# Dropping PE waits on ACT and DVE that the PE stream appears to inherit from other waits, in the windowed-attention pipeline

A Trainium2 kernel in raw Bass, reviewed for correctness before it was run.

## The reference

~~~python
import numpy as np
import jax
import jax.numpy as jnp
def _softmax(x, axis=-1):
    return jax.nn.softmax(x, axis=axis)
def _gelu(x):
    return jax.nn.gelu(x, approximate=True)
def _silu(x):
    return jax.nn.silu(x)
def _sigmoid(x):
    return jax.nn.sigmoid(x)
def _layernorm(x, axis=-1, eps=1e-5):
    m = jnp.mean(x, axis=axis, keepdims=True)
    v = jnp.var(x, axis=axis, keepdims=True)
    return (x - m) / jnp.sqrt(v + eps)
def _scatter_add(tgt, idx, src, axis=0):
    return tgt.at[idx].add(src)
def _segment_sum(src, seg, n):
    return jax.ops.segment_sum(src, seg, n)
kernel_name = 'mk_conv_preact_d1_conv_nchw128_cfd58e'
def setup_inputs(seed: int = 0):
    np.random.seed(seed)
    _w = jnp.asarray
    def _rec_inputs():
        import jax
        import jax.numpy as jnp
        _gk = jax.random.key(seed)
        x = -0.0003929 + 0.9999 * jax.random.normal(jax.random.fold_in(_gk, 1), (2, 128, 256, 256), jnp.float32)
        return x
    x = _rec_inputs()
    def _L0_conv_setup():
        import jax, jax.numpy as jnp
        import numpy as np
        BS = 4
        NH = 8
        DH = 32
        DIN = 128
        DOUT = 128
        H = 256
        W = 256
        B = 2
        key = jax.random.key(seed)
        k1, k2, k3 = jax.random.split(key, 3)
        x = jax.random.normal(k1, (B, DIN, H, W), jnp.float32)
        w_in = jax.random.normal(k2, (3 * NH * DH, DIN), jnp.float32) * 0.05
        b_in = jnp.full((3 * NH * DH,), 0.01, jnp.float32)
        w_out = jax.random.normal(k3, (DOUT, NH * DH), jnp.float32) * 0.05
        b_out = jnp.full((DOUT,), 0.01, jnp.float32)
        d = jnp.abs(jnp.arange(4 * BS, dtype=jnp.float32) - 2 * BS) ** 2.0
        vals = 1.0 / 16.0 * (d[:, None] + d[None, :]).reshape(-1)
        pce = jnp.tile(vals[None, :], (NH, 1)).astype(jnp.float32)
        return {'x': x, 'w_in': w_in, 'b_in': b_in, 'w_out': w_out, 'b_out': b_out, 'pce': pce}
    _L0_conv_all = _L0_conv_setup()
    _L0_conv_in = {k: v for k, v in _L0_conv_all.items() if k in ('w_in', 'b_in', 'w_out', 'b_out', 'pce', )}
    del _L0_conv_all
    return {
        "x": x,
        "L0_conv_w_in": _L0_conv_in["w_in"],
        "L0_conv_b_in": _L0_conv_in["b_in"],
        "L0_conv_w_out": _L0_conv_in["w_out"],
        "L0_conv_b_out": _L0_conv_in["b_out"],
        "L0_conv_pce": _L0_conv_in["pce"],
    }
def reference(x, L0_conv_w_in, L0_conv_b_in, L0_conv_w_out, L0_conv_b_out, L0_conv_pce):
    import jax
    import jax.numpy as jnp
    def _L0_conv_ref(x, w_in, b_in, w_out, b_out, pce):
        import jax, jax.numpy as jnp
        import numpy as np
        BS = 4
        NH = 8
        DH = 32
        DIN = 128
        DOUT = 128
        H = 256
        W = 256
        B = 2
        Bx, din, Hx, Wx = x.shape
        hb = Wx // BS
        vb = Hx // BS
        xt = jnp.swapaxes(x, 1, 3)
        xt = xt.reshape(Bx, hb, BS, vb, BS, din).transpose(0, 1, 3, 2, 4, 5)
        proj = xt @ w_in.T + b_in
        q = proj[..., :NH * DH]
        kv = proj[..., NH * DH:]
        kv = jnp.pad(kv, ((0, 0), (1, 1), (1, 1), (0, 0), (0, 0), (0, 0)))
        kv = jnp.concatenate((kv[:, :-2], kv[:, 1:-1], kv[:, 2:]), axis=3)
        kv = jnp.concatenate((kv[:, :, :-2], kv[:, :, 1:-1], kv[:, :, 2:]), axis=4)
        q = q.reshape(Bx, hb, vb, BS * BS, NH, DH).swapaxes(3, 4)
        k = kv[..., :NH * DH].reshape(Bx, hb, vb, 9 * BS * BS, NH, DH).swapaxes(3, 4)
        v = kv[..., NH * DH:].reshape(Bx, hb, vb, 9 * BS * BS, NH, DH).swapaxes(3, 4)
        a0 = jnp.arange(BS)
        a1 = jnp.arange(3 * BS)
        net = a1[None, :] + BS - a0[:, None]
        idx = (4 * BS * net)[:, None, :, None] + net[None, :, None, :]
        idx = idx.reshape(BS * BS, 9 * BS * BS)
        bias = pce[:, idx]
        ex = jnp.zeros((hb, 3 * BS), bool).at[0, :BS].set(True).at[-1, 2 * BS:].set(True)
        ey = jnp.zeros((vb, 3 * BS), bool).at[0, :BS].set(True).at[-1, 2 * BS:].set(True)
        blocked = ex[:, None, :, None] | ey[None, :, None, :]
        cut = jnp.where(blocked, jnp.inf, 0.0).reshape(hb, vb, 1, 1, 9 * BS * BS)
        amask = -(bias[None, None] + cut)
        scale = 1.0 / jnp.sqrt(jnp.float32(DH))
        scores = jnp.einsum('bhvnqd,bhvnkd->bhvnqk', q, k) * scale + amask
        attn = jax.nn.softmax(scores, axis=-1)
        out = jnp.einsum('bhvnqk,bhvnkd->bhvnqd', attn, v)
        out = out.swapaxes(3, 4).reshape(Bx, hb, vb, BS * BS, NH * DH)
        out = out @ w_out.T + b_out
        out = out.reshape(Bx, hb, vb, BS, BS, DOUT).swapaxes(2, 3).reshape(Bx, Wx, Hx, DOUT)
        return jnp.swapaxes(out, 1, 3)
    def _gn(v, G=32, eps=1e-5):
        B_, C_, H_, W_ = v.shape
        g = v.reshape(B_, G, C_ // G, H_, W_)
        m = jnp.mean(g, axis=(2, 3, 4), keepdims=True)
        s = jnp.var(g, axis=(2, 3, 4), keepdims=True)
        return ((g - m) / jnp.sqrt(s + eps)).reshape(v.shape)
    def _ln_c(v, eps=1e-6):
        m = jnp.mean(v, axis=1, keepdims=True)
        s = jnp.var(v, axis=1, keepdims=True)
        return (v - m) / jnp.sqrt(s + eps)
    def _ln_t(v, eps=1e-5):
        m = jnp.mean(v, axis=-1, keepdims=True)
        s = jnp.var(v, axis=-1, keepdims=True)
        return (v - m) / jnp.sqrt(s + eps)
    def _to_tokens(v):
        B_, C_, H_, W_ = v.shape
        return v.reshape(B_, C_, H_ * W_).transpose(0, 2, 1)
    def _from_tokens(t, like):
        B_, C_, H_, W_ = like.shape
        return t.transpose(0, 2, 1).reshape(B_, C_, H_, W_)
    x = x + _L0_conv_ref(_gn(x), L0_conv_w_in, L0_conv_b_in, L0_conv_w_out, L0_conv_b_out, L0_conv_pce)
    return x
_drawn_inputs = setup_inputs
def setup_inputs(seed=0):
    import zlib
    import numpy as np
    out = dict(_drawn_inputs(seed))
    spreads = {'L0_conv_b_in': (0.009999999776482582, 0.2), 'L0_conv_b_out': (0.009999999776482582, 0.2)}
    factors = {}
    for name, (base, spread) in spreads.items():
        noise = np.random.default_rng([zlib.crc32(name.encode()), seed]).standard_normal(out[name].shape)
        drawn = base * np.exp(spread * noise) if base else spread * noise
        out[name] = jnp.asarray(drawn.astype(out[name].dtype))
    for name, factor in factors.items():
        out[name] = (out[name] * factor).astype(out[name].dtype)
    return out
~~~

## The kernel before

This version passed the check below.

~~~python
from contextlib import ExitStack
import concourse.bass as bass
from concourse import mybir
from concourse.alu_op_type import AluOpType as ALU
BATCH, CH, HEIGHT, WIDTH = 2, 128, 256, 256
HEADS, HEAD_DIM, BLOCK = 8, 32, 4
GROUP_CH = 4
EPS = 1e-5
SCALE = HEAD_DIM ** -0.5
PARTS = 128
HG = 2
HPG = HEADS // HG
QB = BLOCK * BLOCK
WIN = 3 * BLOCK
STRIP = 2 * BLOCK
KROWS = STRIP + 2 * BLOCK
STRIPS = HEIGHT // STRIP
ALL_STRIPS = BATCH * STRIPS
QUADS = WIDTH // (4 * BLOCK)
STEPS = QUADS + 1
SPAN = 4 * BLOCK
PAD = 3 * BLOCK
XCOLS = STEPS * SPAN
PLAIN_ROWS, BLOCKED_ROWS = 0, 1
BLOCKED = 1.0e30
BIG = 3.0e38
PRE_PIECES = 4
STAT_ROWS = 16
STAT_LOADS = HEIGHT // STAT_ROWS
STAT_PIECE = 512
STAT_PIECES = STAT_ROWS * WIDTH // STAT_PIECE
def build(nc, x, w_in_t, b_in_c, w_out_t, b_out_c, pce, ident_d, group_avg_d, head_mask_d, out):
    f32 = mybir.dt.float32
    ACT = mybir.ActivationFunctionType
    ctx = ExitStack()
    with ctx:
        def sb(name, shape):
            return ctx.enter_context(nc.sbuf_tensor(name, shape, f32))
        def pb(name):
            return ctx.enter_context(nc.psum_tensor(name, [PARTS, 512], f32))
        def sem(name):
            return ctx.enter_context(nc.semaphore(name))
        w_in = sb("w_in", [PARTS, 3 * HEADS * HEAD_DIM])
        w_out = sb("w_out", [PARTS, HG, CH])
        b_in = sb("b_in", [PARTS, 3 * HG])
        b_out = sb("b_out", [PARTS, 1])
        ident = sb("ident", [PARTS, PARTS])
        group_avg = sb("group_avg", [PARTS, PARTS])
        head_mask = sb("head_mask", [PARTS, HPG])
        stats = sb("stats", [PARTS, BATCH * STAT_LOADS * STAT_PIECES, 6])
        stat_in = sb("stat_in", [PARTS, 2, STAT_ROWS * WIDTH])
        moments = sb("moments", [PARTS, BATCH, 2])
        var_eps = sb("var_eps", [PARTS, BATCH])
        minus_half = sb("minus_half", [PARTS, BATCH])
        norm_all = sb("norm_all", [PARTS, BATCH, 2])
        norm_now = sb("norm_now", [PARTS, 2])
        bias_raw = sb("bias_raw", [PARTS, WIN, WIN])
        bias_all = sb("bias_all", [PARTS, 2, 2, 3, WIN, WIN])
        x_strip = sb("x_strip", [PARTS, 2, KROWS, XCOLS])
        y_strip = sb("y_strip", [PARTS, 2, STRIP, WIDTH])
        xh = sb("xh", [PARTS, 3, SPAN, KROWS])
        k_keep = sb("k_keep", [PARTS, HG, XCOLS, STRIP])
        k_win = sb("k_win", [PARTS, 3, HG, 6 * BLOCK, KROWS])
        v_sb = sb("v_sb", [PARTS, 2, 2, HEADS * HEAD_DIM])
        pre_x = stat_in[:, 0, 0:XCOLS * STRIP]
        q_lin = sb("q_lin", [PARTS, HG, 8 * QB])
        q_diag = sb("q_diag", [PARTS, 3, HG, 2, 4, HPG * QB])
        probs = sb("probs", [PARTS, 2, 4, 2, 4 * BLOCK, KROWS])
        minus_max = sb("minus_max", [PARTS, 2, 8])
        row_sum = sb("row_sum", [PARTS, 2, 8])
        inv_sum = sb("inv_sum", [PARTS, 2, 8])
        pt_sb = sb("pt_sb", [PARTS, 2, 4, 2, 2, PARTS])
        o_sb = sb("o_sb", [PARTS, HG, 8 * QB])
        k_bank, v_bank, q_bank, o_bank = pb("k_bank"), pb("v_bank"), pb("q_bank"), pb("o_bank")
        s_bank = [pb("s_bank0"), pb("s_bank1")]
        t_bank = [pb("t_bank0"), pb("t_bank1")]
        loaded_const = sem("loaded_const")
        bias_in = sem("bias_in")
        stat_loaded = [sem("stat_loaded0"), sem("stat_loaded1")]
        stat_read = [sem("stat_read0"), sem("stat_read1")]
        dve_step = sem("dve_step")
        avg_in, avg_out, var_ready, rstd_ready = sem("avg_in"), sem("avg_out"), sem("var_ready"), sem("rstd_ready")
        cleared_pool = sem("cleared_pool")
        x_loaded = sem("x_loaded")
        y_stored = sem("y_stored")
        xh_ready = sem("xh_ready")
        k_made, k_ready, k_carried = sem("k_made"), sem("k_ready"), sem("k_carried")
        k_upper, k_filled = sem("k_upper"), sem("k_filled")
        pre_xh, pre_made, pre_kept = sem("pre_xh"), sem("pre_made"), sem("pre_kept")
        q_made, q_biased, q_ready = sem("q_made"), sem("q_biased"), sem("q_ready")
        v_made, v_ready = sem("v_made"), sem("v_ready")
        s_made = sem("s_made")
        biased = sem("biased")
        exp_done = sem("exp_done")
        inverted = sem("inverted")
        normed = sem("normed")
        t_made = sem("t_made")
        pt_act, pt_dve = sem("pt_act"), sem("pt_dve")
        o_made, o_ready, y_made, y_ready = sem("o_made"), sem("o_ready"), sem("y_made"), sem("y_ready")
        N_CONST = 7
        N_BIAS = QB
        START = 32
        def at(n):
            return n + START
        def step_no(G, u):
            return G * STEPS + u
        def quad_no(G, t):
            return G * QUADS + t
        def before(G, t):
            return (G - 1, QUADS - 1) if isinstance(t, int) and t == 0 else (G, t - 1)
        def buf(u):
            return 2 if u == 0 else u % 2
        def over_images(eng, image_start, body, drain):
            def strip(G, row_kinds, prev, then):
                body(G, 0, 0, row_kinds, prev, then)
                with eng.Fori(0, QUADS // 2 - 1) as k:
                    body(G, k * 2 + 1, 1, row_kinds, True, then)
                    body(G, k * 2 + 2, 0, row_kinds, True, then)
                body(G, QUADS - 1, 1, row_kinds, True, then)
            with eng.Fori(0, BATCH) as b:
                base = b * STRIPS
                image_start(b, base)
                strip(base, (BLOCKED_ROWS, PLAIN_ROWS), False, True)
                with eng.Fori(1, STRIPS - 1) as g:
                    strip(base + g, (PLAIN_ROWS, PLAIN_ROWS), True, True)
                strip(base + (STRIPS - 1), (PLAIN_ROWS, BLOCKED_ROWS), True, False)
                drain(base + (STRIPS - 1))
        def window(par, i, r):
            return probs[:, par, i, r, BLOCK * (i % 2):BLOCK * (i % 2) + WIN, BLOCK * r:BLOCK * r + WIN]
        first = lambda t: isinstance(t, int) and t == 0
        last = lambda t: isinstance(t, int) and t == QUADS - 1
        PRE_COLS = XCOLS * STRIP // (2 * PRE_PIECES)
        block = ctx.enter_context(nc.Block())
        @block.sync
        def _(sp):
            for produced in (x_loaded, y_stored):
                sp.sem_inc(produced, START)
            for dst, src in ((w_in[:], w_in_t), (w_out[:], w_out_t), (b_in[:], b_in_c), (b_out[:], b_out_c),
                             (ident[:], ident_d), (group_avg[:], group_avg_d), (head_mask[:], head_mask_d)):
                sp.dma_start(dst, src).then_inc(loaded_const, 16)
            for b in range(BATCH):
                with sp.Fori(0, STAT_LOADS // 2) as n:
                    for par in range(2):
                        sp.wait_ge(stat_read[par], at(n + b * STAT_LOADS // 2))
                        src = x[b, :, bass.ds((n * 2 + par) * STAT_ROWS, STAT_ROWS), :]
                        sp.dma_start(stat_in[:, par, :], src.rearrange("c h w -> c (h w)")).then_inc(stat_loaded[par], 16)
            def load(G, b, row0, rows, to_row):
                sp.wait_ge(y_ready, at(quad_no(G - 1, 0)))
                sp.wait_ge(x_loaded, at(G * 16))
                sp.dma_start(x_strip[:, bass.ds(G % 2, 1), to_row:to_row + rows, PAD:PAD + WIDTH]
                             .rearrange("c a h w -> c (a h) w"),
                             x[bass.ds(b, 1), :, bass.ds(row0, rows), :].rearrange("b c h w -> (b c) h w")
                             ).then_inc(x_loaded, 16)
            def store(G, b, g):
                sp.wait_ge(y_ready, at(quad_no(G + 1, 0)))
                sp.dma_start(out[bass.ds(b, 1), :, bass.ds(g * STRIP, STRIP), :].rearrange("b c h w -> (b c) (h w)"),
                             y_strip[:, bass.ds(G % 2, 1)].rearrange("c a h w -> c (a h w)")).then_inc(y_stored, 16)
            sp.wait_ge(cleared_pool, 1)
            with sp.Fori(0, BATCH) as b:
                base = b * STRIPS
                load(base, b, 0, KROWS - BLOCK, BLOCK)
                with sp.Fori(0, STRIPS - 2) as g:
                    load(base + (g + 1), b, g * STRIP + (STRIP - BLOCK), KROWS, 0)
                    store(base + g, b, g)
                load(base + (STRIPS - 1), b, HEIGHT - KROWS + BLOCK, KROWS - BLOCK, 0)
                store(base + (STRIPS - 2), b, STRIPS - 2)
                store(base + (STRIPS - 1), b, STRIPS - 1)
            sp.wait_ge(y_stored, at(16 * ALL_STRIPS))
        @block.tensor
        def _(pe):
            for made in (k_made, q_made, v_made, s_made, t_made, o_made, y_made, pre_made):
                pe.sem_inc(made, START)
            pe.wait_ge(loaded_const, 16 * N_CONST)
            pe.wait_ge(avg_in, 1)
            nc.tensor.matmul(o_bank[:, 0:2 * BATCH], group_avg[:], moments[:].rearrange("p b m -> p (b m)"),
                             start=True, stop=True).then_inc(avg_out, 1)
            def project_k(G, u, x_buf):
                pe.wait_ge(xh_ready, at(step_no(G, u) + 1))
                pe.wait_ge(k_ready, at(step_no(G, u)))
                for g in range(HG):
                    c0 = (HG + g) * PARTS
                    mm = nc.tensor.matmul(k_bank[:, g * 128:(g + 1) * 128], w_in[:, c0:c0 + PARTS],
                                          xh[:, x_buf, :, STRIP:], start=True, stop=True)
                mm.then_inc(k_made, 1)
            def project_q(G, u, x_buf):
                pe.wait_ge(q_biased, at(step_no(G, u)))
                xq = xh[:, x_buf, :, BLOCK:BLOCK + STRIP].rearrange("p w (r h) -> p r w h", h=BLOCK)
                for g in range(HG):
                    mm = nc.tensor.matmul(q_bank[:, g * 128:(g + 1) * 128], w_in[:, g * PARTS:(g + 1) * PARTS],
                                          xq, start=True, stop=True)
                mm.then_inc(q_made, 1)
            def project_v(G, u, x_buf):
                pe.wait_ge(v_ready, at(step_no(G, u)))
                for c in range(2):
                    mm = nc.tensor.matmul(v_bank[:, c * 256:(c + 1) * 256],
                                          xh[:, x_buf, c * 8:(c + 1) * 8, :].rearrange("p w h -> p (w h)"),
                                          w_in[:, 2 * HG * PARTS:], start=True, stop=True)
                mm.then_inc(v_made, 1)
            def scores(G, t, par, i):
                J = quad_no(G, t)
                if i == 0:
                    pe.wait_ge(k_filled, at(step_no(G, t) + 2))
                    pe.wait_ge(k_carried, at(step_no(G, t) + 1))
                if i <= 1:
                    pe.wait_ge(q_ready, at(step_no(G, t) + 1 + i))
                pe.wait_ge(biased, at(J * 8 + 2 * (i - 1)))
                this, after = 2 if first(t) else par, 1 - par
                for r in range(2):
                    for g in range(HG):
                        mm = nc.tensor.matmul(
                            s_bank[i % 2][64 * g:64 * (g + 1), 144 * r:144 * (r + 1)],
                            q_diag[:, this, g, r, 3] if i == 0 else q_diag[:, after, g, r, i - 1],
                            k_win[:, par, g, BLOCK * i:BLOCK * i + WIN, BLOCK * r:BLOCK * r + WIN],
                            start=True, stop=True)
                mm.then_inc(s_made, 1)
            def transposes(G, t, par, i):
                J = quad_no(G, t)
                pe.wait_ge(normed, at(J * 8 + 2 * i + 2))
                pe.wait_ge(pt_act if i % 2 == 0 else pt_dve, at(J * 2 + i // 2))
                for r in range(2):
                    for slot in range(2):
                        half = 1 - slot if i < 2 else slot
                        mm = nc.tensor.transpose(t_bank[i % 2][:, (2 * r + slot) * 128:(2 * r + slot + 1) * 128],
                                                 probs[:, par, i, r, half * 8:(half + 1) * 8, :].rearrange("p w h -> p (w h)"),
                                                 ident[:])
                mm.then_inc(t_made, 1)
            def weigh_v(G, t, par):
                J = quad_no(G, t)
                pe.wait_ge(pt_act, at(J * 2 + 2))
                pe.wait_ge(pt_dve, at(J * 2 + 2))
                pe.wait_ge(v_ready, at(step_no(G, t) + 2))
                pe.wait_ge(y_ready, at(J))
                this, after = par, 1 - par
                for g in range(HG):
                    for v, i0, i1, slot in ((v_sb[:, after, 0], 0, 4, 0), (v_sb[:, this, 1], 0, 2, 1),
                                            (v_sb[:, after, 1], 2, 4, 1)):
                        for h in range(HPG):
                            c0 = (g * HPG + h) * QB
                            p = pt_sb[:, par, i0:i1, :, slot, c0:c0 + QB].rearrange("p i r q -> p r i q")
                            o = o_bank[32 * h:32 * (h + 1), g * 128:(g + 1) * 128].rearrange("p (r i q) -> p r i q", r=2, i=4)
                            mm = nc.tensor.matmul(
                                o[:, :, i0:i1, :],
                                v[:, (g * HPG + h) * HEAD_DIM:(g * HPG + h + 1) * HEAD_DIM], p,
                                start=slot == 0, stop=i0 == 2)
                mm.then_inc(o_made, 1)
            def project_out(G, t, par):
                pe.wait_ge(o_ready, at(quad_no(G, t) + 1))
                for g in range(HG):
                    o = o_sb[:, g].rearrange("p (r iw h) -> p r h iw", r=2, h=BLOCK)
                    mm = nc.tensor.matmul(o_bank[:, 256:384], w_out[:, g], o, start=g == 0, stop=g == HG - 1)
                mm.then_inc(y_made, 1)
            def image_start(b, G):
                pe.wait_ge(pre_xh, at(b + 1))
                pe.wait_ge(k_ready, at(step_no(G, 0)))
                pe.wait_ge(v_ready, at(step_no(G, 0)))
                for n in range(2 * PRE_PIECES * HG):
                    piece, g = n // HG, n % HG
                    c0 = (HG + g) * PARTS
                    pe.wait_ge(pre_kept, at(b * (2 * PRE_PIECES * HG) + (n - 1)))
                    nc.tensor.matmul((k_bank, v_bank)[n % 2][:, 0:PRE_COLS], w_in[:, c0:c0 + PARTS],
                                     pre_x[:, piece * PRE_COLS:(piece + 1) * PRE_COLS],
                                     start=True, stop=True).then_inc(pre_made, 1)
                pe.wait_ge(pre_kept, at(b * (2 * PRE_PIECES * HG) + 2 * PRE_PIECES * HG))
                for u in range(2):
                    project_k(G, u, buf(u))
                    project_q(G, u, buf(u))
            def body(G, t, par, row_kinds, prev, then):
                G1, t1 = before(G, t)
                scores(G, t, par, 0)
                if prev or not first(t):
                    transposes(G1, t1, 1 - par, 0)
                    transposes(G1, t1, 1 - par, 1)
                scores(G, t, par, 1)
                if prev or not first(t):
                    transposes(G1, t1, 1 - par, 2)
                    transposes(G1, t1, 1 - par, 3)
                if not last(t):
                    project_k(G, t + 2, par)
                    project_q(G, t + 2, par)
                elif then:
                    project_k(G + 1, 0, buf(0))
                    project_q(G + 1, 0, buf(0))
                scores(G, t, par, 2)
                if prev or not first(t):
                    weigh_v(G1, t1, 1 - par)
                if first(t):
                    project_v(G, 0, buf(0))
                if last(t) and then:
                    project_k(G + 1, 1, buf(1))
                    project_q(G + 1, 1, buf(1))
                scores(G, t, par, 3)
                project_v(G, t + 1, 1 - par)
                if prev or not first(t):
                    project_out(G1, t1, 1 - par)
            def drain(G):
                for i in range(4):
                    transposes(G, QUADS - 1, 1, i)
                weigh_v(G, QUADS - 1, 1)
                project_out(G, QUADS - 1, 1)
            over_images(pe, image_start, body, drain)
        @block.scalar
        def _(act):
            for q in range(QB):
                ww, hh = q // BLOCK, q % BLOCK
                src = bass.AP(pce.tensor, 16 * (BLOCK - ww) + (BLOCK - hh), [[256, HEADS], [16, WIN], [1, WIN]])
                act.dma_start(bias_raw[q::QB], src).then_inc(bias_in, 16)
            act.wait_ge(loaded_const, 16 * N_CONST)
            for produced in (k_ready, q_biased, exp_done, pt_act, o_ready, pre_kept):
                act.sem_inc(produced, START)
            def keep_k(G, u, win):
                U = step_no(G, u)
                act.wait_ge(k_made, at(U + 1))
                act.wait_ge(s_made, at(4 * (quad_no(G, u) - 2)))
                act.wait_ge(k_carried, at(U - 1))
                for g in range(HG):
                    ins = nc.scalar.activation(
                        k_win[:, win, g, 2 * BLOCK:, STRIP:],
                        k_bank[:, g * 128:(g + 1) * 128].rearrange("p (w h) -> p w h", h=STRIP),
                        ACT.Identity, bias=b_in[:, HG + g:HG + g + 1])
                ins.then_inc(k_ready, 1)
            def bias_q(G, u):
                act.wait_ge(q_made, at(step_no(G, u) + 1))
                act.wait_ge(q_ready, at(step_no(G, u)))
                for g in range(HG):
                    ins = nc.scalar.activation(q_lin[:, g], q_bank[:, g * 128:(g + 1) * 128],
                                               ACT.Identity, bias=b_in[:, g:g + 1])
                ins.then_inc(q_biased, 1)
            def exps(G, t, par, i):
                J = quad_no(G, t)
                for r in range(2):
                    n = 2 * i + r
                    act.wait_ge(biased, at(J * 8 + n + 1))
                    w = window(par, i, r)
                    nc.scalar.activation(w, w, ACT.Exp, bias=minus_max[:, par, n:n + 1], scale=-1.0,
                                         accum_out=row_sum[:, par, n:n + 1]).then_inc(exp_done, 1)
            def keep_pt(G, t, par, i):
                act.wait_ge(t_made, at(quad_no(G, t) * 4 + i + 1))
                nc.scalar.activation(pt_sb[:, par, i].rearrange("p r s c -> p (r s c)"), t_bank[i % 2][:],
                                     ACT.Identity).then_inc(pt_act, 1)
            def keep_o(G, t):
                J = quad_no(G, t)
                act.wait_ge(o_made, at(J + 1))
                act.wait_ge(y_made, at(J))
                for g in range(HG):
                    ins = nc.scalar.activation(o_sb[:, g], o_bank[:, g * 128:(g + 1) * 128], ACT.Identity,
                                               bias=b_in[:, 2 * HG + g:2 * HG + g + 1])
                ins.then_inc(o_ready, 1)
            def image_start(b, G):
                act.wait_ge(k_filled, at(step_no(G, 0)))
                for n in range(2 * PRE_PIECES * HG):
                    piece, g = n // HG, n % HG
                    act.wait_ge(pre_made, at(b * (2 * PRE_PIECES * HG) + (n + 1)))
                    keep = k_keep[:, g].rearrange("p w h -> p (w h)")
                    nc.scalar.activation(keep[:, piece * PRE_COLS:(piece + 1) * PRE_COLS],
                                         (k_bank, v_bank)[n % 2][:, 0:PRE_COLS], ACT.Identity,
                                         bias=b_in[:, HG + g:HG + g + 1]).then_inc(pre_kept, 1)
                keep_k(G, 0, 2)
                bias_q(G, 0)
                keep_k(G, 1, 0)
                bias_q(G, 1)
            def body(G, t, par, row_kinds, prev, then):
                G1, t1 = before(G, t)
                if prev or not first(t):
                    keep_pt(G1, t1, 1 - par, 0)
                exps(G, t, par, 0)
                exps(G, t, par, 1)
                if prev or not first(t):
                    keep_pt(G1, t1, 1 - par, 2)
                if not last(t):
                    keep_k(G, t + 2, 1 - par)
                    bias_q(G, t + 2)
                elif then:
                    keep_k(G + 1, 0, 2)
                    bias_q(G + 1, 0)
                exps(G, t, par, 2)
                if prev or not first(t):
                    keep_o(G1, t1)
                if last(t) and then:
                    keep_k(G + 1, 1, 0)
                    bias_q(G + 1, 1)
                exps(G, t, par, 3)
            def drain(G):
                keep_pt(G, QUADS - 1, 1, 0)
                keep_pt(G, QUADS - 1, 1, 2)
                keep_o(G, QUADS - 1)
            over_images(act, image_start, body, drain)
        @block.gpsimd
        def _(pool):
            nc.gpsimd.memset(x_strip[:], 0.0).then_inc(cleared_pool, 1)
            nc.gpsimd.memset(minus_half[:], -0.5).then_inc(cleared_pool, 1)
            pool.wait_ge(cleared_pool, 2)
            pool.wait_ge(var_ready, 1)
            nc.gpsimd.tensor_tensor(norm_all[:, :, 1], var_eps[:], minus_half[:], ALU.pow).then_inc(rstd_ready, 1)
            for produced in (q_ready, normed):
                pool.sem_inc(produced, START)
            def spread_q(G, u, par):
                U = step_no(G, u)
                pool.wait_ge(q_biased, at(U + 1))
                pool.wait_ge(s_made, at(4 * (quad_no(G, u) - 2) + 1))
                for g in range(HG):
                    ins = nc.gpsimd.tensor_tensor(
                        q_diag[:, par, g].rearrange("p r i (h q) -> p h (r i) q", h=HPG),
                        q_lin[:, g].rearrange("p (b q) -> p b q", q=QB).unsqueeze(1).to_broadcast([PARTS, HPG, 8, QB]),
                        head_mask[:].unsqueeze(2).unsqueeze(3).to_broadcast([PARTS, HPG, 8, QB]), ALU.mult)
                ins.then_inc(q_ready, 1)
            def norms(G, t, par, i):
                pool.wait_ge(inverted, at(quad_no(G, t) * 4 + i + 1))
                for r in range(2):
                    n = 2 * i + r
                    w = window(par, i, r)
                    nc.gpsimd.tensor_tensor(w, w, inv_sum[:, par, n:n + 1].unsqueeze(2).to_broadcast([PARTS, WIN, WIN]),
                                            ALU.mult).then_inc(normed, 1)
            def image_start(b, G):
                for u in range(2):
                    spread_q(G, u, buf(u))
            def body(G, t, par, row_kinds, prev, then):
                norms(G, t, par, 0)
                if not last(t):
                    spread_q(G, t + 2, par)
                elif then:
                    spread_q(G + 1, 0, buf(0))
                norms(G, t, par, 1)
                norms(G, t, par, 2)
                if last(t) and then:
                    spread_q(G + 1, 1, buf(1))
                norms(G, t, par, 3)
            over_images(pool, image_start, body, lambda G: None)
        @block.vector
        def _(dve):
            chain = [0]
            def then(ins):
                chain[0] += 1
                ins.then_inc(dve_step, 1)
                dve.wait_ge(dve_step, chain[0])
            for produced in (stat_read[0], stat_read[1], pre_xh, xh_ready, k_upper, k_filled, k_carried,
                             v_ready, biased, inverted, pt_dve, y_ready):
                dve.sem_inc(produced, START)
            nc.vector.memset(probs[:], 0.0)
            for b in range(BATCH):
                with dve.Fori(0, STAT_LOADS // 2) as n:
                    for par in range(2):
                        dve.wait_ge(stat_loaded[par], (n + (b * STAT_LOADS // 2 + 1)) * 16)
                        for k in range(STAT_PIECES):
                            piece = (n * 2 + (b * STAT_LOADS + par)) * STAT_PIECES + k
                            ins = nc.vector.bn_stats(
                                stats[:, bass.ds(piece, 1), :].rearrange("p a s -> p (a s)"),
                                stat_in[:, par, k * STAT_PIECE:(k + 1) * STAT_PIECE])
                        ins.then_inc(stat_read[par], 1)
            then(nc.vector.memset(var_eps[:], 0.0))
            for b in range(BATCH):
                n = STAT_LOADS * STAT_PIECES
                then(nc.vector.bn_aggr(moments[:, b, :], stats[:, b * n:(b + 1) * n, :].rearrange("p a s -> p (a s)")))
            then(nc.vector.tensor_tensor(var_eps[:], moments[:, :, 0], moments[:, :, 0], ALU.mult))
            nc.vector.tensor_tensor(moments[:, :, 1], moments[:, :, 1], var_eps[:], ALU.add).then_inc(avg_in, 1)
            dve.wait_ge(avg_out, 1)
            avg = o_bank[:, 0:2 * BATCH].rearrange("p (b m) -> p b m", m=2)
            then(nc.vector.tensor_copy(norm_all[:, :, 0], avg[:, :, 0]))
            then(nc.vector.tensor_tensor(var_eps[:], norm_all[:, :, 0], norm_all[:, :, 0], ALU.mult))
            then(nc.vector.tensor_tensor(var_eps[:], avg[:, :, 1], var_eps[:], ALU.subtract))
            nc.vector.tensor_scalar(var_eps[:], var_eps[:], EPS, None, ALU.add).then_inc(var_ready, 1)
            dve.wait_ge(bias_in, 16 * N_BIAS)
            for row in range(2):
                for blocked in range(2):
                    variant = BLOCKED_ROWS if blocked else PLAIN_ROWS
                    for col in range(3):
                        then(nc.vector.tensor_copy(bias_all[:, row, variant, col], bias_raw[:]))
                    tables = bias_all[:, row, variant]
                    edge = tables[:, 0, 0:BLOCK, :]
                    then(nc.vector.tensor_scalar(edge, edge, BLOCKED, None, ALU.add))
                    edge = tables[:, 2, WIN - BLOCK:, :]
                    then(nc.vector.tensor_scalar(edge, edge, BLOCKED, None, ALU.add))
                    if blocked:
                        rows = slice(0, BLOCK) if row == 0 else slice(WIN - BLOCK, WIN)
                        edge = tables[:, :, :, rows].rearrange("p c w h -> p (c w) h")
                        then(nc.vector.tensor_scalar(edge, edge, BLOCKED, None, ALU.add))
            dve.wait_ge(rstd_ready, 1)
            dve.wait_ge(loaded_const, 16 * N_CONST)
            columns_due = dve.alloc_register("columns_due")
            dve.reg_mov(columns_due, 1 + START)
            def normalise(G, u, x_buf):
                U = step_no(G, u)
                if isinstance(u, int) and u == 0:
                    dve.wait_ge(x_loaded, at(G * 16 + 16))
                dve.wait_ge(v_made, at(U - 2 if isinstance(u, int) and u > 0 else U - 1))
                src = x_strip[:, bass.ds(G % 2, 1), :, bass.ds(u * SPAN, SPAN)].rearrange("p a h w -> p w (a h)")
                nc.vector.tensor_scalar(xh[:, x_buf], src, norm_now[:, 0:1], norm_now[:, 1:2],
                                        ALU.subtract, ALU.mult).then_inc(xh_ready, 1)
            def fill_k(G, u, win):
                dve.wait_ge(s_made, at(4 * (quad_no(G, u) - 2)))
                kept = k_keep[:, :, bass.ds(u * SPAN, SPAN), :]
                nc.vector.tensor_scalar(k_win[:, win, :, 2 * BLOCK:, 0:STRIP], kept, 1.0, None,
                                        ALU.mult).then_inc(k_upper, 1)
                dve.wait_ge(k_upper, at(step_no(G, u) + 1))
                dve.wait_ge(k_ready, at(step_no(G, u) + 1))
                nc.vector.tensor_scalar(kept, k_win[:, win, :, 2 * BLOCK:, STRIP:], 1.0, None,
                                        ALU.mult).then_inc(k_filled, 1)
            def carry_k(G, u, win, to_win):
                dve.wait_ge(s_made, at(4 * (quad_no(G, u) - 1)))
                dve.wait_ge(k_filled, at(step_no(G, u) + 1))
                nc.vector.tensor_copy(k_win[:, to_win, :, 0:2 * BLOCK, :],
                                      k_win[:, win, :, 4 * BLOCK:, :]).then_inc(k_carried, 1)
            def keep_v(G, u, par):
                dve.wait_ge(v_made, at(step_no(G, u) + 1))
                dve.wait_ge(o_made, at(quad_no(G, 0) if isinstance(u, int) and u == 0 else quad_no(G, u) - 1))
                nc.vector.tensor_copy(v_sb[:, par].rearrange("p c n -> p (c n)"), v_bank[:]).then_inc(v_ready, 1)
            def add_bias(G, t, par, i, row_kinds):
                if i == 0:
                    dve.wait_ge(t_made, at(quad_no(G, t) * 4 - 4))
                dve.wait_ge(s_made, columns_due)
                dve.reg_add(columns_due, columns_due, 1)
                col = 0 if first(t) and i == 0 else 2 if last(t) and i == 3 else 1
                for r in range(2):
                    n = 2 * i + r
                    nc.vector.tensor_tensor_reduce(
                        out=window(par, i, r),
                        in0=s_bank[i % 2][:, 144 * r:144 * (r + 1)].rearrange("p (w h) -> p w h", h=WIN),
                        in1=bias_all[:, r, row_kinds[r], col], scale=1.0, scalar=BIG, op0=ALU.add, op1=ALU.min,
                        accum_out=minus_max[:, par, n:n + 1]).then_inc(biased, 1)
            def invert(G, t, par, i):
                dve.wait_ge(exp_done, at(quad_no(G, t) * 8 + 2 * i + 2))
                nc.vector.reciprocal(inv_sum[:, par, 2 * i:2 * i + 2],
                                     row_sum[:, par, 2 * i:2 * i + 2]).then_inc(inverted, 1)
            def keep_pt(G, t, par, i):
                dve.wait_ge(t_made, at(quad_no(G, t) * 4 + i + 1))
                nc.vector.tensor_copy(pt_sb[:, par, i].rearrange("p r s c -> p (r s c)"),
                                      t_bank[i % 2][:]).then_inc(pt_dve, 1)
            def residual(G, t):
                dve.wait_ge(y_made, at(quad_no(G, t) + 1))
                x_in = x_strip[:, bass.ds(G % 2, 1), BLOCK:BLOCK + STRIP, bass.ds(t * SPAN + PAD, SPAN)]
                nc.vector.scalar_tensor_tensor(
                    out=y_strip[:, bass.ds(G % 2, 1), :, bass.ds(t * SPAN, SPAN)].rearrange("p a h w -> p (a h) w"),
                    in0=o_bank[:, 256:384].rearrange("p (h w) -> p h w", w=SPAN), scalar=b_out[:],
                    in1=x_in.rearrange("p a h w -> p (a h) w"), op0=ALU.add, op1=ALU.add).then_inc(y_ready, 1)
            steps_before = chain[0]
            def image_start(b, G):
                dve.wait_ge(xh_ready, at(step_no(G, 0)))
                nc.vector.tensor_scalar(norm_now[:], norm_all[:, bass.ds(b, 1), :].rearrange(
                    "p a s -> p (a s)"), 1.0, None, ALU.mult).then_inc(dve_step, 1)
                dve.wait_ge(dve_step, b + (steps_before + 1))
                dve.wait_ge(x_loaded, at(G * 16 + 16))
                dve.wait_ge(pre_made, at(b * (2 * PRE_PIECES * HG)))
                src = x_strip[:, bass.ds(G % 2, 1), 0:STRIP, :].rearrange("p a h w -> p w (a h)")
                nc.vector.tensor_scalar(pre_x[:].rearrange("p (w h) -> p w h", h=STRIP), src,
                                        norm_now[:, 0:1], norm_now[:, 1:2],
                                        ALU.subtract, ALU.mult).then_inc(pre_xh, 1)
                normalise(G, 0, buf(0))
                normalise(G, 1, buf(1))
                dve.wait_ge(pre_kept, at(b * (2 * PRE_PIECES * HG) + 2 * PRE_PIECES * HG))
                fill_k(G, 0, 2)
                carry_k(G, 0, 2, 0)
                fill_k(G, 1, 0)
                carry_k(G, 1, 0, 1)
            def body(G, t, par, row_kinds, prev, then):
                G1, t1 = before(G, t)
                add_bias(G, t, par, 0, row_kinds)
                if prev or not first(t):
                    keep_pt(G1, t1, 1 - par, 1)
                if not last(t):
                    normalise(G, t + 2, par)
                elif then:
                    normalise(G + 1, 0, buf(0))
                    normalise(G + 1, 1, buf(1))
                add_bias(G, t, par, 1, row_kinds)
                invert(G, t, par, 0)
                if prev or not first(t):
                    keep_pt(G1, t1, 1 - par, 3)
                add_bias(G, t, par, 2, row_kinds)
                invert(G, t, par, 1)
                if not last(t):
                    fill_k(G, t + 2, 1 - par)
                elif then:
                    fill_k(G + 1, 0, 2)
                    carry_k(G + 1, 0, 2, 0)
                if first(t):
                    keep_v(G, 0, 0)
                add_bias(G, t, par, 3, row_kinds)
                if not last(t):
                    carry_k(G, t + 2, 1 - par, par)
                elif then:
                    fill_k(G + 1, 1, 0)
                    carry_k(G + 1, 1, 0, 1)
                invert(G, t, par, 2)
                if first(t):
                    dve.wait_ge(y_stored, at(G * 16 - 16))
                keep_v(G, t + 1, 1 - par)
                invert(G, t, par, 3)
                if prev or not first(t):
                    residual(G1, t1)
            def drain(G):
                keep_pt(G, QUADS - 1, 1, 1)
                keep_pt(G, QUADS - 1, 1, 3)
                residual(G, QUADS - 1)
            over_images(dve, image_start, body, drain)
def kernel(x, L0_conv_w_in, L0_conv_b_in, L0_conv_w_out, L0_conv_b_out, L0_conv_pce):
    import numpy as np
    import concourse.bacc as bacc
    from concourse.bass_utils import run_bass_kernel_spmd
    x, w_in, b_in, w_out, b_out, pce = (
        np.asarray(a) for a in (x, L0_conv_w_in, L0_conv_b_in, L0_conv_w_out, L0_conv_b_out, L0_conv_pce))
    head_of = np.arange(PARTS) // HEAD_DIM
    group_of = np.arange(PARTS) // GROUP_CH
    arrays = {
        "x_d": np.ascontiguousarray(x),
        "w_in_d": np.ascontiguousarray(w_in.T),
        "b_in_d": np.ascontiguousarray(b_in.reshape(-1, PARTS).T),
        "w_out_d": np.ascontiguousarray(w_out.T.reshape(HG, PARTS, CH).transpose(1, 0, 2)),
        "b_out_d": np.ascontiguousarray(b_out.reshape(CH, 1)),
        "pce_d": np.ascontiguousarray(pce),
        "ident_d": np.eye(PARTS, dtype=np.float32),
        "group_avg_d": (group_of[:, None] == group_of[None, :]).astype(np.float32) / GROUP_CH,
        "head_mask_d": np.where(head_of[:, None] == np.arange(HPG)[None, :], np.float32(-SCALE), np.float32(0)),
    }
    nc = bacc.Bacc("TRN2", target_bir_lowering=False, num_devices=1)
    aps = {n: nc.dram_tensor(n, a.shape, mybir.dt.float32, kind="ExternalInput").ap() for n, a in arrays.items()}
    out = nc.dram_tensor("out_d", x.shape, mybir.dt.float32, kind="ExternalOutput").ap()
    build(nc, aps["x_d"], aps["w_in_d"], aps["b_in_d"], aps["w_out_d"], aps["b_out_d"], aps["pce_d"],
          aps["ident_d"], aps["group_avg_d"], aps["head_mask_d"], out)
    r = run_bass_kernel_spmd(nc, [arrays], core_ids=[0])
    return r.results[0]["out_d"]
~~~

## The change

The change thins the waits that the PE issues in front of its projections, scores, transposes and value products. In the steady state each dropped wait is meant to follow from another wait the PE has already made, through program order on DVE, ACT or GPSIMD and the waits those engines make. Where the strip or image boundary changes the order (steps 0 and 1 of a strip), the explicit waits stay. Arithmetic, layouts and buffers are unchanged; only PE sequencer work is saved.

~~~diff
--- before.py
+++ after.py
@@ -175,23 +175,26 @@
             nc.tensor.matmul(o_bank[:, 0:2 * BATCH], group_avg[:], moments[:].rearrange("p b m -> p (b m)"),
                              start=True, stop=True).then_inc(avg_out, 1)
             def project_k(G, u, x_buf):
                 pe.wait_ge(xh_ready, at(step_no(G, u) + 1))
-                pe.wait_ge(k_ready, at(step_no(G, u)))
+                if isinstance(u, int) and u <= 1:
+                    pe.wait_ge(k_ready, at(step_no(G, u)))
                 for g in range(HG):
                     c0 = (HG + g) * PARTS
                     mm = nc.tensor.matmul(k_bank[:, g * 128:(g + 1) * 128], w_in[:, c0:c0 + PARTS],
                                           xh[:, x_buf, :, STRIP:], start=True, stop=True)
                 mm.then_inc(k_made, 1)
             def project_q(G, u, x_buf):
-                pe.wait_ge(q_biased, at(step_no(G, u)))
+                if isinstance(u, int) and u <= 1:
+                    pe.wait_ge(q_biased, at(step_no(G, u)))
                 xq = xh[:, x_buf, :, BLOCK:BLOCK + STRIP].rearrange("p w (r h) -> p r w h", h=BLOCK)
                 for g in range(HG):
                     mm = nc.tensor.matmul(q_bank[:, g * 128:(g + 1) * 128], w_in[:, g * PARTS:(g + 1) * PARTS],
                                           xq, start=True, stop=True)
                 mm.then_inc(q_made, 1)
             def project_v(G, u, x_buf):
-                pe.wait_ge(v_ready, at(step_no(G, u)))
+                if isinstance(u, int) and u <= 1:
+                    pe.wait_ge(v_ready, at(step_no(G, u)))
                 for c in range(2):
                     mm = nc.tensor.matmul(v_bank[:, c * 256:(c + 1) * 256],
                                           xh[:, x_buf, c * 8:(c + 1) * 8, :].rearrange("p w h -> p (w h)"),
                                           w_in[:, 2 * HG * PARTS:], start=True, stop=True)
@@ -199,12 +202,12 @@
             def scores(G, t, par, i):
                 J = quad_no(G, t)
                 if i == 0:
                     pe.wait_ge(k_filled, at(step_no(G, t) + 2))
-                    pe.wait_ge(k_carried, at(step_no(G, t) + 1))
                 if i <= 1:
                     pe.wait_ge(q_ready, at(step_no(G, t) + 1 + i))
-                pe.wait_ge(biased, at(J * 8 + 2 * (i - 1)))
+                if i > 0:
+                    pe.wait_ge(biased, at(J * 8 + 2 * (i - 1)))
                 this, after = 2 if first(t) else par, 1 - par
                 for r in range(2):
                     for g in range(HG):
                         mm = nc.tensor.matmul(
@@ -215,9 +218,10 @@
                 mm.then_inc(s_made, 1)
             def transposes(G, t, par, i):
                 J = quad_no(G, t)
                 pe.wait_ge(normed, at(J * 8 + 2 * i + 2))
-                pe.wait_ge(pt_act if i % 2 == 0 else pt_dve, at(J * 2 + i // 2))
+                if i >= 2:
+                    pe.wait_ge(pt_act if i % 2 == 0 else pt_dve, at(J * 2 + 1))
                 for r in range(2):
                     for slot in range(2):
                         half = 1 - slot if i < 2 else slot
                         mm = nc.tensor.transpose(t_bank[i % 2][:, (2 * r + slot) * 128:(2 * r + slot + 1) * 128],
@@ -227,10 +231,8 @@
             def weigh_v(G, t, par):
                 J = quad_no(G, t)
                 pe.wait_ge(pt_act, at(J * 2 + 2))
                 pe.wait_ge(pt_dve, at(J * 2 + 2))
-                pe.wait_ge(v_ready, at(step_no(G, t) + 2))
-                pe.wait_ge(y_ready, at(J))
                 this, after = par, 1 - par
                 for g in range(HG):
                     for v, i0, i1, slot in ((v_sb[:, after, 0], 0, 4, 0), (v_sb[:, this, 1], 0, 2, 1),
                                             (v_sb[:, after, 1], 2, 4, 1)):
~~~

## The check

The check is the build for the chip, then a run in the instruction-level simulator with its race detector on. The run must end, and the outputs must be finite and agree with the reference within bounds. The ways it can end:

A. it passes
B. a data race: two accesses to the same memory (SBUF, PSUM or DRAM) that nothing orders, a PSUM bank conflict among them
C. a semaphore race: a wait that different increments can meet, or an increment or clear that is not ordered with a wait and can change what the wait sees
D. deadlock or hang: instructions wait on each other for ever, whether the build finds the cycle, the simulator stops, or the run times out
E. NaN or inf turns up in an output or on the way
F. wrong values: finite, but they differ from the reference by more than the check allows
G. a read of memory that was never written or still holds another tile's data, or an access out of bounds
H. the build refuses the kernel: no space, an operand or instruction that the hardware rules do not allow, or a check of the builder such as low-precision accumulation
I. the chip stops the program with an error

## The review, before the run

Only PE waits are removed, so no new deadlock is possible, and no shape, dtype or numeric result changes by construction. The risk is a lost ordering. U is `step_no(G, t)` and J is `quad_no(G, t)`.

**s_bank[0], `scores(t,0)`.** The old wait `biased >= 8J-2` meant that `add_bias(t-1,2)` had finished reading the bank. The kept wait `pe.wait_ge(k_filled, at(step_no(G, t) + 2))` is met by `fill_k(t+1)`. DVE issues that in body t-1 after `add_bias(...,2)`. At a strip start it is `fill_k(G+1,1,0)`, after `add_bias(15,3)`. At an image start everything of the previous image precedes it. s_bank[1] keeps its `biased >= 8J` wait at i=1.

**k_win, `k_carried >= U+1`.** `carry_k(t)` runs in body t-2 and `fill_k(t+1)` in body t-1. At the boundaries the order is fill 0, carry 0, fill 1, so `k_filled >= U+2` covers the carry. `fill_k` also waits on `k_ready`, which covers the rows ACT writes.

**k_bank, `project_k(t+2)`.** It needs `keep_k(t+1)` finished. PE waits `xh_ready >= U+3`, met by `normalise(t+2)` in DVE body t. `fill_k(t+1)`, which waited `k_ready >= U+2`, is earlier on DVE. For u=2 that fill is in `image_start` or at the end of the previous strip. Steps 0 and 1 keep the explicit wait; this matters because both normalises of the next strip run ahead of its fills.

**q_bank, `project_q(t+2)`.** `scores(t,1)` comes earlier on PE and waits `q_ready >= U+2`. `spread_q(t+1)` produces that count only after `q_biased >= U+2`, so `bias_q(t+1)` has read the bank.

**v_bank, `project_v(t+1)`, step 2 and later.** `scores(t,3)` just before it waits `biased >= 8J+4`, which is `add_bias(t,1)` in DVE body t. `keep_v(t)` ended body t-1. Step 1 has no such cover in body 0, because `keep_v(0)` comes after `add_bias(0,2)`; its wait is kept.

**t_bank, `transposes(t,0)` and `(t,1)`.** They need `pt_act` and `pt_dve >= 2J`. `weigh_v(t-1)` waited for exactly `2(J-1)+2 = 2J` on both, one body earlier. In the drain, `weigh_v(14)` in body 15 does this. In the second image, the previous drain does it. For i=2,3 the new constant `J * 2 + 1` equals the old `J*2 + i//2`.

**o_bank and v_sb, `weigh_v(t)`.** `pt_dve >= 2J+2` is `keep_pt(t,3)` in DVE body t+1 or in the drain. `keep_v(t+1)` and `residual(t-1)` are both in body t, earlier on DVE. This covers the dropped `v_ready` and `y_ready` waits, including the bank conflict with `residual` on `o_bank[:, 256:384]`. The read of `o_bank` by `keep_o` is still covered by `o_ready` in `project_out`.

**Does the detector accept such chains?** The passing version already needs them. GPSIMD `norms` reads what ACT `exps` wrote, for i of 0, 2 and 3 ordered only through DVE's `invert`. `load` reuses `x_strip` on `y_ready`, which covers earlier `normalise` reads by DVE order. Loops over `g` increment on the last instruction alone.

**`isinstance(u, int) and u <= 1`.** Loop steps are expressions, literal u=2 comes from body 0 and u=16 from body 15. Only the intended steps keep waits.

**Semaphores.** Increments are untouched and each compute semaphore keeps one producer engine. `image_start` keeps its `k_ready` and `v_ready` waits, so the pre-pass on `k_bank` and `v_bank` is still protected.

**Reads and values.** Every first read of `k_win`, `v_sb` and `q_diag` still follows its producer, so no stale or unwritten data appears.

The least trust goes to `scores(t,0)`: two removed waits now rest on `fill_k`, one of them on its placement after `add_bias(...,2)` in the DVE body. That placement holds for first, middle and last quads.

Chances: A 94%, B 3%, C 1%, D 0.5%, E 0.2%, F 0.5%, G 0.3%, H 0.3%, I 0.2%.
Forecast: A.

## The result

The version passed the check.

## An earlier try

An earlier version of this change failed with a data race:

~~~text
PsumBankConflict: PSUM bank conflict (core 0): Activation READ(k_bank) and the earlier PE WRITE(k_bank) both use PSUM bank 0, partitions 0-31, and nothing orders them: the earlier instruction is PE instruction #23 and engine Activation is only synchronized with PE instructions through #19. Two engines may not access one 2048-byte PSUM bank within the same 32-partition quadrant at the same time, reads included and whether or not their bytes overlap (here partitions 0-127 on PE and 0-127 on Activation): the bank is one single-ported RAM per partition and the hardware does not arbitrate. On trn2 the NEFF runs to completion and NRT reports TRAINIUM_NC_ERROR_TYPE_PSUM_COLLISION (NRT_EXEC_COMPLETED_WITH_ERR, code 1004), a colliding read can return corrupted data and a colliding Activation or DVE write is mostly dropped; measured for every pairing of a PE write, an Activation read or write and a DVE read or write in one block, clean across quadrants and across banks. Order the two with a semaphore wait, or put them on different banks. (neuron-cc's scheduler fences such pairs, in a pass concourse does not run; Tile serializes the accesses to each PSUM bank.)
[cut]
~~~

From that version to this one:

~~~diff
--- before.py
+++ after.py
@@ -176,12 +176,16 @@
                              start=True, stop=True).then_inc(avg_out, 1)
             def project_k(G, u, x_buf):
                 pe.wait_ge(xh_ready, at(step_no(G, u) + 1))
+                if isinstance(u, int) and u <= 1:
+                    pe.wait_ge(k_ready, at(step_no(G, u)))
                 for g in range(HG):
                     c0 = (HG + g) * PARTS
                     mm = nc.tensor.matmul(k_bank[:, g * 128:(g + 1) * 128], w_in[:, c0:c0 + PARTS],
                                           xh[:, x_buf, :, STRIP:], start=True, stop=True)
                 mm.then_inc(k_made, 1)
             def project_q(G, u, x_buf):
+                if isinstance(u, int) and u <= 1:
+                    pe.wait_ge(q_biased, at(step_no(G, u)))
                 xq = xh[:, x_buf, :, BLOCK:BLOCK + STRIP].rearrange("p w (r h) -> p r w h", h=BLOCK)
                 for g in range(HG):
                     mm = nc.tensor.matmul(q_bank[:, g * 128:(g + 1) * 128], w_in[:, g * PARTS:(g + 1) * PARTS],
~~~

## Which parts matter

Each of these was run through the same check:

- the change without its part at lines 179 to 179 (from `pe.wait_ge(k_ready, at(step_no(G, u)))`) of the kernel before: passed the check
- the change without its part at lines 186 to 186 (from `pe.wait_ge(q_biased, at(step_no(G, u)))`) of the kernel before: passed the check
- the change without its part at lines 203 to 206 (from `pe.wait_ge(k_carried, at(step_no(G, t) + 1))`) of the kernel before: passed the check

## Why

The change removes only PE waits. It holds because each lost ordering is implied by another PE wait, or because the explicit wait is kept at steps 0 and 1 of a strip. Below, U is `step_no(G, t)` and J is `quad_no(G, t)`.

**k_bank and q_bank, where the earlier try broke.** The earlier try had no `k_ready` wait in `project_k` and no `q_biased` wait in `project_q`. At an image start PE issues `project_k` and `project_q` for step 0, then both for step 1. `project_k` then waited only for `xh_ready`. DVE runs `normalise(G, 0, buf(0))` and `normalise(G, 1, buf(1))` back to back, before any `fill_k`. So `xh_ready` says nothing about whether ACT's `keep_k(G, 0, 2)` has read `k_bank`.

The message fits this. Counting only matmuls, from 1, the group average is #1 and the sixteen pre-pass matmuls are #2 to #17. Then `project_k` of step 0 is #18 and #19, `project_q` is #20 and #21, and `project_k` of step 1 is #22 and #23. ACT was synchronised through #19, its own `k_made`, while #23 already wrote the bank. That numbering is an inference from the match.

The fix added both step-0 and step-1 guards, and that version passed. For step 1 the guard `pe.wait_ge(k_ready, at(step_no(G, u)))` demands that the `keep_k` of step 0 is complete.

The strip boundary has the same shape. In the last quad, DVE issues both `normalise(G + 1, ...)` calls before the fills of that strip.

For later steps the cover is real. `normalise(t+2)` sits in DVE body t, after `fill_k(t+1)`, which waited `k_ready` at U+2. For `q_bank`, `scores(t,1)` waits `q_ready` at U+2. That count comes from `spread_q(t+1)`, which waited for `bias_q(t+1)`.

**v_bank.** For step 2 and later, `scores(t,3)` waits for `add_bias(t,1)`, and `keep_v(t)` lies in DVE body t-1. Step 1 lacks this cover, because `keep_v(G, 0, 0)` comes after `add_bias(...,2)` in body 0. The guard keeps the explicit wait there.

**s_bank[0] and the carried keys.** `pe.wait_ge(k_filled, at(step_no(G, t) + 2))` is met by `fill_k(t+1)`. DVE issues it after `add_bias(t-1,2)` and after `carry_k(t)`. Moving `fill_k` above `add_bias(t, par, 2, row_kinds)` in the DVE body would take the first of these away from the `k_filled` wait.

**t_bank.** `weigh_v(t-1)` already waited for 2J on both `pt_act` and `pt_dve`, one PE body before `transposes(t,0)` in steady state, or in the previous image's drain at the start of the second image. For i of 2 and 3, `J * 2 + 1` is the old value.

**o_bank and v_sb.** `pt_dve` at 2J+2 comes from `keep_pt(t,3)` in DVE body t+1, or in the drain after the last quad. `keep_v(t+1)` and `residual(t-1)` both lie earlier on DVE. `keep_o` is still covered by `o_ready` in `project_out`.

**What the runs leave open.** Each of the three part-left-out runs restores old waits: `k_ready`, `q_biased`, or the pair in `scores`. More waits on a passing order were expected to pass, so these runs do not test whether any guard is needed. The earlier try lacked both the k and the q guard, and the printed report names only `k_bank`. By reading, the k guard alone would leave `bias_q` of step 0 unordered against `project_q` of step 1 (not run). By reading, the guards at u equal to 0 are covered by other waits (not run). Removing the `project_v` guard was not run.

## On a chip

No run on a chip is shown. The Trainium skill, page "PSUM — Partial Sum Buffer", says that two engines on one bank and quadrant at the same time raise an error and can return wrong data without any arbitration, so every inherited ordering on a PSUM bank here must also hold in silicon. Several of them rest on a later DVE instruction's increment implying that earlier DVE accesses are finished; the pass shows the detector accepts this, and no chip run shown tests it.

## The review in hindsight

The forecast was right. The deciding step was to find, for each removed wait, the instruction that meets a remaining one, and to separate steady state from boundaries. For `k_bank` the review wrote: "Steps 0 and 1 keep the explicit wait; this matters because both normalises of the next strip run ahead of its fills." The earlier try supports the need for a guard: without the k and q guards the detector reported PE and ACT on `k_bank`.

One small gap remains. The sentence speaks of the next strip, while the message, by matmul count, points to `image_start`, where both `normalise` calls also precede the fills. The review gave the least trust to `scores(t,0)`, yet the failing run, by matmul count, points to step 1 at the image start.

The claim that the detector accepts chains through a third engine was checked against code in the version that had passed, which was sound support.

## What to carry to other kernels

When a wait is dropped because another wait implies it, name the instruction that meets the remaining wait and check that its increment cannot come before the access to be protected has finished; where that access is on another engine, this takes a wait, not issue order. Repeat this for the first steps of each loop and image, where work is issued ahead: here one `xh_ready` wait covers `k_bank` in steady state and not at step 1. A run that only puts old waits back shows little about which waits are needed; the run with the k and q guards missing shows at least that `k_bank` needs an ordering there.
